# A change to a kernel

A Trainium2 kernel in raw Bass. Each change is traced through the code before it is run; then its result is given, and at the end why.

## The inputs

The reference program's inputs, by name, type and shape:

~~~text
x: float32 [8, 64, 512]
ctx_1024: float32 [8, 1601, 512]
mask_BxS2_bk0: bool [8, 1601]
L0_xattn_kv_gate: float32 []
L0_xattn_gamma_media: float32 [512]
L0_xattn_beta_media: float32 [512]
L0_xattn_gamma_lat: float32 [512]
L0_xattn_beta_lat: float32 [512]
L0_xattn_Wq: float32 [512, 512]
L0_xattn_Wk: float32 [512, 512]
L0_xattn_Wv: float32 [512, 512]
L0_xattn_Wout: float32 [512, 512]
L0_ffn_shared_w1: float32 [2048, 512]
L0_ffn_shared_w2: float32 [512, 2048]
L0_ffn_experts_w1: float32 [8, 2048, 512]
L0_ffn_experts_w2: float32 [8, 512, 2048]
L0_ffn_gate_w: float32 [8, 512]
~~~

## The kernel

This version passes the check below. Parts that the changes do not touch are left out, as marked.

~~~python
from contextlib import ExitStack
import concourse.bass as bass
from concourse import mybir
F32 = mybir.dt.float32
# ... lines 5 to 10 stand in the diff
P = 128
EPS = 1e-5
WEIGHT_SCALE = 256.0
UNSCALE = 1.0 / WEIGHT_SCALE
MASKED = -1e30
LOWEST = -3.0e38
def perceiver_kernel(nc, x, ctx_in, mask, kv_gate, gamma_media, beta_media, gamma_media_cols, gamma_lat, beta_lat,
                     wq, wk_t, wv, wout, w1, w2, gate_w_t, kv_latents, out):
    B, NQ, D = x.shape
    F = ctx_in.shape[1]
    HEADS = 8
    DH = D // HEADS
    DT = D // P
    TOK = B * NQ
    TT = TOK // P
    HQ_TILES = HEADS * NQ // P
# ... lines 27 to 34 left out
    CH = 416
    LAST = KEYS - (CHUNKS - 1) * CH
    LAST_MEDIA = LAST - NQ
    assert LAST <= 512 and FULL == 12 and DT == 4 and HQ_TILES == 4 and TT == 4
    es = ExitStack()
    first_half = ExitStack()
    with es:
        def keep(name, shape, dt):
            return es.enter_context(nc.sbuf_tensor(name, shape, dt))
        def sb(name, shape, dt):
            return first_half.enter_context(nc.sbuf_tensor(name, shape, dt))
        def sem(name):
            return es.enter_context(nc.semaphore(name))
        xres = keep("residual", [P, TT, D], F32)
        oT = [keep("heads_t_hi", [P, HQ_TILES, TOK], F16), keep("heads_t_lo", [P, HQ_TILES, TOK], F16)]
        ident = keep("ident", [P, P], F32)
# ... lines 51 to 54 left out
        pT = [[sb(f"probs_t{i}_{h}", [P, KT, P], F16) for h in ("hi", "lo")] for i in range(2)]
# ... lines 56 to 94 left out
        s_id, s_half, s_zero = sem("ident_ready"), sem("minus_half_ready"), sem("q_blockdiag_zeroed")
# ... lines 96 to 99 left out
        s_whi, s_wlo = sem("weights_hi"), sem("weights_lo")
# ... lines 101 to 127 left out
        def cells(t, last, tiles=range(KT)):
# ... lines 129 to 131 left out
        block = first_half.enter_context(nc.Block())
        @block.sync
        def _(sp):
            sp.dma_start(xres[:], x.rearrange("b n d -> (b n) d").rearrange("(t p) d -> p t d", p=P)).then_inc(s_xin, 16)
            sp.dma_start(wq_f, wq.rearrange("(t p) n -> p t n", p=P)).then_inc(s_wq, 16)
            sp.dma_start(wk_f, wk_t.rearrange("(t p) n -> p t n", p=P)).then_inc(s_wk, 16)
            sp.dma_start(wv_f, wv.rearrange("(t p) n -> p t n", p=P)).then_inc(s_wv, 16)
            sp.wait_ge(s_lat, 2 * TT)
            sp.dma_start(kv_latents.rearrange("(t p) d -> p t d", p=P), kvl).then_inc(s_kvst, 16)
            sp.wait_ge(s_kvst, 16)
            def load_batch(b, first):
                if first:
                    sp.wait_ge(s_whi, 3)
                    sp.wait_ge(s_wlo, 3)
                    sp.wait_ge(s_bk, 1)
                else:
                    sp.wait_ge(s_nh, KT * b)
                    sp.wait_ge(s_nl, KT * b)
                    sp.wait_ge(s_mf, b)
                bs = bass.ds(b, 1) if not isinstance(b, int) else slice(b, b + 1)
                sp.dma_start(xs[:, 0:FULL, :], ctx_in[bs, 0:FULL * P, :].rearrange("o (t p) d -> p (o t) d", p=P)).then_inc(s_ctx, 16)
                sp.dma_start(xs[0:REM, FULL, :], ctx_in[bs, FULL * P:F, :].rearrange("o p d -> (o p) d")).then_inc(s_ctx, 16)
                sp.dma_start(xs[0:NQ, LAT, :], kv_latents.rearrange("(b n) d -> b n d", n=NQ)[bs, :, :].rearrange("o p d -> (o p) d")).then_inc(s_ctx, 16)
                sp.dma_start(mask_u8[:, :], mask[bs, :].broadcast_to((P, F))).then_inc(s_mk, 16)
            load_batch(0, True)
            with sp.Fori(1, B) as b:
                load_batch(b, False)
        @block.gpsimd
        def _(pool):
            pool.dma_start(gl_bc, gamma_lat.broadcast_to((P, D))).then_inc(s_aff, 16)
            pool.dma_start(bl_bc, beta_lat.broadcast_to((P, D))).then_inc(s_aff, 16)
            pool.dma_start(gm_bc[:], gamma_media.broadcast_to((P, D))).then_inc(s_aff, 16)
            pool.dma_start(bm_bc[:], beta_media.broadcast_to((P, D))).then_inc(s_aff, 16)
            pool.dma_start(gm_col[:], gamma_media_cols).then_inc(s_aff, 16)
            pool.dma_start(gate_c[:], kv_gate.broadcast_to((P, 1))).then_inc(s_aff, 16)
            pool.memset(ident[:], 0.0).then_inc(s_id, 1)
            pool.memset(masked[:], MASKED).then_inc(s_half, 1)
            pool.memset(half[:], -0.5).then_inc(s_half, 1)
            pool.wait_ge(s_id, 1)
            pool.affine_select(out=ident[:], in_=ident[:], compare_op=ALU.not_equal, fill=1.0, base=0,
                               pattern=[[-1, P]], channel_multiplier=1).then_inc(s_id, 1)
            pool.wait_ge(s_half, 2)
            for n in range(2):
                pool.wait_ge(s_st, 3 * (n + 1))
                pool.tensor_tensor(rstd[:, 0:TT], mv[:, 0:TT, 1], half[:, 0:TT], ALU.pow).then_inc(s_rs, 1)
            def media_rstd(n):
                pool.wait_ge(s_ve, n)
                pool.tensor_tensor(rstd[:], mv[:, :, 1], half[:], ALU.pow).then_inc(s_rd, 1)
            def mask_bias(b1):
                pool.wait_ge(s_mk, b1 * 16)
                pool.tensor_tensor(pool_spare[:], masked[:], masked[:], ALU.add)
                pool.tensor_copy(mask_f[:], mask_u8[:]).then_inc(s_mc, 1)
                pool.wait_ge(s_mc, b1)
                pool.tensor_tensor(mask_f[:], mask_f[:], masked[:, 0:1].broadcast_to((P, F)), ALU.mult).then_inc(s_mf, 1)
            media_rstd(1)
            mask_bias(1)
            with pool.Fori(1, B) as b:
                media_rstd(b + 1)
                pool.wait_ge(s_sfree, CHUNKS * HQ_TILES * b)
                mask_bias(b + 1)
        @block.scalar
        def _(act):
# ... lines 194 to 196 left out
            split_hi(wqs[0], wq_f, WEIGHT_SCALE).then_inc(s_whi, 1)
            act.wait_ge(s_wk, 16)
            split_hi(wk[0][:], wk_f, WEIGHT_SCALE).then_inc(s_whi, 1)
            act.wait_ge(s_wv, 16)
            split_hi(wvs[0][:], wv_f, WEIGHT_SCALE).then_inc(s_whi, 1)
# ... lines 202 to 204 left out
            act.wait_ge(s_zero, 1)
# ... lines 206 to 212 left out
            def take(kind, b):
# ... lines 214 to 222 left out
                if kind[0] == "P":
                    dst = pT[kind[1] % 2][0]
                    if kind[2] < 3:
                        split_hi(dst[:, 4 * kind[2]:4 * kind[2] + 4, :], p[:].rearrange("p (k q) -> p k q", q=P)).then_inc(done, 1)
                    else:
                        split_hi(dst[0:REM, FULL, :], p[0:REM, 0:P])
                        split_hi(dst[0:NQ, LAT, :], p[0:NQ, P:2 * P]).then_inc(done, 1)
                elif kind[0] == "x":
                    i = kind[1]
                    if i < 12:
                        act.activation(xT[0][:, i % 4, (i // 4) * 512:(i // 4) * 512 + 512], p[:], ACT.Copy,
                                       scale=gm_col[:, i % 4:i % 4 + 1]).then_inc(done, 1)
                    elif i == 12:
                        for dt in range(DT):
                            last = act.activation(xT[0][:, dt, FULL * P:F], p[:, dt * REM:(dt + 1) * REM], ACT.Copy,
                                                  scale=gm_col[:, dt:dt + 1])
# ... lines 239 to 296 left out
        def _(dve):
# ... lines 298 to 377 left out
            def take(kind, b):
# ... lines 379 to 387 left out
                if kind[0] == "P":
                    hi, lo = pT[kind[1] % 2]
# ... lines 390 to 418 left out
            def chunk_max(t, c, b):
# ... lines 420 to 422 left out
                lo = c * CH
# ... lines 424 to 439 left out
            def attended(t, b):
# ... lines 441 to 452 left out
                dve.scalar_tensor_tensor(usb[:, 0, :], pul[:], unorm[:, 1:2], usb[:, 1, :], ALU.mult, ALU.add).then_inc(s_u, 1)
            def row_low(tiles, b):
                for k in tiles:
                    n = NQ if k == LAT else P
                    dve.wait_ge(s_nh, KT * b + k + 1)
                    dve.tensor_tensor(xn[1][0:n, k, :], xs[0:n, k, :], xn[0][0:n, k, :], ALU.subtract).then_inc(s_nl, 1)
            def normalise(tiles, n):
                dve.wait_ge(s_rd, n)
                for k in tiles:
                    dve.tensor_scalar(xs[:, k, :], xs[:, k, :], mv[:, k, 0:1], rstd[:, k:k + 1],
                                      ALU.subtract, ALU.mult).then_inc(s_norm, 1)
# ... lines 464 to 468 left out
            def batch(b, first, last):
                if not first:
                    attended(3, b - 1)
                dve.tensor_copy(qb_now[:], qb_all[:, bass.ds(b * HQ_TILES, HQ_TILES)]).then_inc(s_qbn, 1)
# ... lines 473 to 528 left out
        def _(pe):
            def product(out_, lhs, rhs, first, last):
                pe.matmul(out_, lhs[0], rhs[0], start=first, stop=False)
                pe.matmul(out_, lhs[0], rhs[1], start=False, stop=False)
                return pe.matmul(out_, lhs[1], rhs[0], start=False, stop=last)
# ... lines 534 to 539 left out
            pe.wait_ge(s_wlo, 1)
# ... lines 541 to 631 left out
            pe.wait_ge(s_wlo, 3)
# ... lines 633 to 666 left out
                attend_all(3)
            p_rounds = [[], [], [], []]
            batch(0, True, False)
            with pe.Fori(1, B - 1) as b:
                batch(b, False, False)
            batch(B - 1, False, True)
# ... lines 673 to 687 stand in the diff
    DT = D // P
    TOK = TT * P
    NQ = P // 2
# ... lines 691 to 754 stand in the diff
            for k, w in enumerate((w1, w2)):
                if not first:
                    sp.wait_ge(s_wh[k], NJ * s + j - 1)
                    sp.wait_ge(s_wlo[k], NJ * s + j - 1)
                sp.dma_start(wst[k][j % 2][:], w[sets, j].rearrange("o p t h -> p (o t) h")).then_inc(s_wl[k][j % 2], 16)
        for j in range(NJ):
            load(0, j, j < 2)
        with sp.Fori(1, NSETS) as s:
# ... lines 763 to 788 stand in the diff
            for b in range(2):
# ... lines 790 to 830 stand in the diff
        def layernorm(src, dst, ready, n, done):
            for i in range(TT):
                dve.wait_ge(ready, i + 1)
                last = dve.bn_stats(stats[:, i, :], src[:, i, :])
            last.then_inc(s_st, 1)
            dve.wait_ge(s_st, 3 * n + 1)
            for i in range(TT):
                last = dve.bn_aggr(mv[:, i, :], stats[:, i, :])
# ... lines 839 to 849 stand in the diff
                r = slice(NQ * b, NQ * b + NQ)
                last = dve.tensor_reduce(smax[r, i:i + 1], pb[i][r, r], AX.X, ALU.max, negate=True)
            last.then_inc(s_mx, 1)
        for i in range(TT):
            dve.wait_ge(s_ex, i + 1)
            dve.reciprocal(srec[:, i:i + 1], ssum[:, i:i + 1]).then_inc(s_rc, 1)
        for i in range(TT):
            dve.wait_ge(s_rc, i + 1)
# ... lines 858 to 874 stand in the diff
            dve.max_index(topi[:, i, :], top[:, i, :], logits[:, i, :]).then_inc(s_g3, 1)
# ... lines 876 to 926 stand in the diff
            pe.matmul(out_, lhs[0], rhs[0], start=first, stop=False)
            pe.matmul(out_, lhs[0], rhs[1], start=False, stop=False)
            return pe.matmul(out_, lhs[1], rhs[0], start=False, stop=last)
        pe.wait_ge(s_wol, 1)
        for i in range(TT):
            for t in range(DT):
                last = product(pb[i][:], [o[:, t, i * P:(i + 1) * P] for o in oT], [w[:, t, :] for w in wo], t == 0, t == DT - 1)
            last.then_inc(s_y, 1)
        for i in range(TT):
            pe.wait_ge(s_n2, i + 1)
            for dt in range(DT):
                last = pe.transpose(pb[4 + i][:, dt * P:(dt + 1) * P], x2n[:, i, dt * P:(dt + 1) * P], ident[:])
            last.then_inc(s_t2, 1)
        for i in range(TT):
            pe.wait_ge(s_c2, i + 1)
            pe.wait_ge(s_x1, i + 1)
            for dt in range(DT):
                last = pe.matmul(pb[i][:, 0:P], x2T[:, i, dt, :], x2T[:, i, dt, :], start=dt == 0, stop=dt == DT - 1)
            last.then_inc(s_ss, 1)
        for i in range(TT):
            pe.wait_ge(s_pn, i + 1)
            pe.matmul(pb[4 + i][:], pbd[:, i, :], x2n[:, i, :], start=True, stop=True).then_inc(s_so, 1)
        for i in range(TT):
            pe.wait_ge(s_n3, i + 1)
            for dt in range(DT):
                last = pe.transpose(pb[i][:, dt * P:(dt + 1) * P], x3n[:, i, dt * P:(dt + 1) * P], ident[:])
            last.then_inc(s_t3, 1)
        pe.wait_ge(s_wol, 2)
# ... lines 955 to 990 stand in the diff
    import numpy as np
    import concourse.bacc as bacc
    from concourse.bass_utils import run_bass_kernel_spmd
    nc = bacc.Bacc("TRN2", target_bir_lowering=False, num_devices=1)
    arrays = {}
# ... lines 996 to 998 left out
    D = x.shape[2]
    DT = D // P
    HC = 512
    w1 = np.concatenate([np.asarray(L0_ffn_shared_w1)[None], np.asarray(L0_ffn_experts_w1)])
    w2 = np.concatenate([np.asarray(L0_ffn_shared_w2)[None], np.asarray(L0_ffn_experts_w2)])
    sets, hidden, _ = w1.shape
    w1 = w1.reshape(sets, hidden // HC, HC, DT, P).transpose(0, 1, 4, 3, 2)
    w2 = w2.reshape(sets, D, hidden // HC, HC // P, P).transpose(0, 2, 4, 3, 1)
# ... lines 1007 to 1009 left out
    perceiver_kernel(
# ... lines 1011 to 1015 left out
        gamma_media=given("gamma_media", gamma_media.reshape(1, D)),
        beta_media=given("beta_media", np.asarray(L0_xattn_beta_media).reshape(1, D)),
        gamma_media_cols=given("gamma_media_cols", gamma_media.reshape(DT, P).T),
        gamma_lat=given("gamma_lat", np.asarray(L0_xattn_gamma_lat).reshape(1, D)),
# ... lines 1020 to 1023 left out
        wout=given("wout", np.asarray(L0_xattn_Wout)),
        w1=given("w1", w1),
# ... lines 1026 to 1032 left out
~~~

## The check

Each version is built for the chip and then run in the instruction-level simulator with its race detector on. The run must end, and the outputs must be finite and agree with the reference within bounds. A version can fail by a data race, a semaphore race, a deadlock, NaN or inf, wrong values, a read of memory that it has not written, or a refusal by the build. The simulator fills memory that was never written with NaN and refuses most reads of bytes that still belong to an earlier tile. The race detector takes semaphore waits and drains, with what follows from them, as order. Queue order serves between TensorE's matmuls and transposes, except in the row-tile case below; on another engine it does not order a compute instruction's write after an earlier compute instruction's read, whatever the distance. It also counts as data races, when nothing orders them, two engines on one PSUM bank and 32-partition quadrant, reads included; two matmuls from different row tiles of one tiling mode into one bank and quadrant; and two Pool instructions in which different Q7 cores both read or both write the same 16 partitions, the cores being counted from each operand's start partition. A wait on an engine's compute instruction covers its earlier compute instructions. Most reads of SBUF or PSUM bytes last written under another tensor's name are refused, padding included.

## Change 1, to the kernel above

~~~diff
--- before.py
+++ after.py
@@ -5,6 +5,7 @@
 F16 = mybir.dt.float16
 U8 = mybir.dt.uint8
 U32 = mybir.dt.uint32
+I32 = mybir.dt.int32
 ALU = mybir.AluOpType
 ACT = mybir.ActivationFunctionType
 AX = mybir.AxisListType
@@ -673,15 +674,6 @@
             give(("U", 3), B - 1)
             give(("V", 3), B - 1)
         first_half.close()
-        if w1 is None:
-            blk2 = es.enter_context(nc.Block())
-            s_dump = sem("dump")
-            @blk2.sync
-            def _(sp):
-                for h in range(2):
-                    sp.dma_start(out[h], oT[h][:]).then_inc(s_dump, 16)
-                sp.wait_ge(s_dump, 32)
-            return
         second_half(nc, es, xres, oT, ident, wout, w1, w2, gate_w_t, out)
 def second_half(nc, es, xres, oT, ident, wout, w1, w2, gate_w_t, out):
     TT, D = xres.shape[1], xres.shape[2]
@@ -691,64 +683,130 @@
     NSETS, NJ, _, _, HC = w1.shape
     HT = HC // P
     E = gate_w_t.shape[2]
+    assert NSETS == E + 1 and E % 2 == 0 and TOK % P == 0
     def sb(name, shape, dt):
         return es.enter_context(nc.sbuf_tensor(name, shape, dt))
     def sem(name):
         return es.enter_context(nc.semaphore(name))
-    wo_f = sb("wout_f32", [P, DT, D], F32)
-    wo = [sb("wout_hi", [P, DT, D], F16), sb("wout_lo", [P, DT, D], F16)]
+    CHUNK = 4 * HC
+    PARITY = NJ * 2 * 2 * CHUNK
+    wbuf = sb("weights_split", [P, 2 * PARITY], F16)
+    def split_weights(parity, j, k):
+        at = [(((parity * NJ + j) * 2 + k) * 2 + h) * CHUNK for h in range(2)]
+        return [wbuf[:, a:a + CHUNK].rearrange("p (t c) -> p t c", t=4) for a in at]
+    place = [PARITY]
+    def early(words, dt, parts):
+        n = words * (2 if dt == F32 else 1)
+        a = wbuf[:, place[0]:place[0] + n]
+        place[0] += n
+        return (a.bitcast(F32) if dt == F32 else a).rearrange("p (t c) -> p t c", t=parts)
+    wo_f = early(DT * D, F32, DT)
+    wo = [early(DT * D, F16, DT) for _ in range(2)]
+    x1 = early(TT * D, F32, TT)
+    x2n = early(TT * D, F32, TT)
+    x2T = early(TT * D, F32, TT).rearrange("p t (d q) -> p t d q", d=DT)
+    x3n = early(TT * D, F32, TT)
+    pbd = early(TT * P, F32, TT)
+    assert place[0] <= 2 * PARITY
+    place[0] = PARITY // 2
+    x3T = [early(DT * TOK, F16, DT) for _ in range(2)]
+    hT = [[early(HT * TOK, F16, HT) for _ in range(2)] for _ in range(2)]
+    hf = early(2 * TOK, F32, 2)
+    assert place[0] <= PARITY
+    x2 = xres
+    x3r = oT
     gw_f = sb("gate_w_f32", [P, DT, E], F32)
     gw = [sb("gate_w_hi", [P, DT, E], F16), sb("gate_w_lo", [P, DT, E], F16)]
-    x1 = sb("x_after_media", [P, TT, D], F32)
-    x2n = sb("x_self_norm", [P, TT, D], F32)
-    x2T = sb("x_self_norm_t", [P, TT, DT, P], F32)
-    acc = sb("x_after_self", [P, TT, D], F32)
-    x3n = sb("x_ffn_norm", [P, TT, D], F32)
-    x3T = [sb("x_ffn_t_hi", [P, DT, TOK], F16), sb("x_ffn_t_lo", [P, DT, TOK], F16)]
     stats = sb("stats2", [P, TT, 6], F32)
     mv = sb("mean_var2", [P, TT, 2], F32)
     rstd = sb("rstd2", [P, TT], F32)
     half = sb("minus_half2", [P, TT], F32)
-    pbd = sb("self_probs", [P, TT, P], F32)
     smax = sb("self_max", [P, TT], F32)
     ssum = sb("self_sum", [P, TT], F32)
     srec = sb("self_rec", [P, TT], F32)
-    iota8 = sb("iota8", [P, E], F32)
+    iota = sb("iota", [P, TOK], F32)
+    ident16 = sb("ident_f16", [P, P], F16)
+    before_f = sb("before_f32", [P, P], F32)
+    before = sb("before", [P, P], F16)
+    ones = sb("ones", [P, P], F16)
     logits = sb("gate_logits", [P, TT, E], F32)
     top = sb("top_values", [P, TT, 8], F32)
     topi = sb("top_index", [P, TT, 8], U32)
     topf = sb("top_index_f", [P, TT, 2], F32)
     gate = sb("gate_step", [P, TT, 4], F32)
-    gates = sb("gates", [P, TT, NSETS], F32)
-    g1hot = sb("gate_second", [P, TT, E], F32)
+    hot = [sb("first_choice", [P, TT, E], F32), sb("second_choice", [P, TT, E], F32)]
+    chosen = sb("chosen", [P, TT, E], F32)
+    chosen16 = sb("chosen_f16", [P, TT, E], F16)
+    gates = sb("gates", [P, TT, E], F32)
+    first_gate = sb("first_gate", [P, TT, E], F32)
+    gsplit = sb("gates_split", [P, TT, E, 2], F16)
+    slot = sb("slot", [P, TT, E], F32)
+    rank1 = sb("rank_step", [P, TT, E], F32)
+    PAD = 4
+    run = sb("block_sums", [1, 4, PAD + E], F32)
+    table = sb("counts", [1, E + E + 1], I32)
     wst = [[sb(f"w{k + 1}_f32_{i}", [P, 4, HC], F32) for i in range(2)] for k in range(2)]
-    wsp = [[[sb(f"w{k + 1}_{h}_{i}", [P, 4, HC], F16) for h in ("hi", "lo")] for i in range(2)] for k in range(2)]
-    hf = sb("hidden_f32", [P, 2, TOK], F32)
-    hT = [[sb(f"hidden_{h}_{i}", [P, HT, TOK], F16) for h in ("hi", "lo")] for i in range(2)]
+    sel = sb("selection", [P, TT, P], F16)
+    selT = sb("selection_t", [P, TOK], F16)
+    gnow = sb("gates_now", [P, TT, 2], F16)
+    gslot = sb("slot_gate", [P, 1], F32)
+    xb = [sb("block_x_hi", [P, DT, P], F16), sb("block_x_lo", [P, DT, P], F16)]
+    bf = sb("block_hidden_f32", [P, 2, HC], F32)
+    bT = [sb("block_hidden_hi", [P, NJ, HC], F16), sb("block_hidden_lo", [P, NJ, HC], F16)]
+    yb = [sb("block_y_hi", [P, D], F16), sb("block_y_lo", [P, D], F16)]
     pb = [es.enter_context(nc.psum_tensor(f"p_bank{i}", [P, 512], F32)) for i in range(8)]
+    p_y, p_t = pb[6], pb[7]
+    p_selT = p_t[:, 0:256].bitcast(F16)
+    p_gate = p_t[:, 256:257]
     s_wo, s_gw = sem("wout_loaded"), sem("gate_w_loaded")
     s_woh, s_wol = sem("wout_hi_ready"), sem("wout_lo_ready")
     s_y, s_x1 = sem("out_projected"), sem("x1_ready")
     s_half, s_zero, s_iota = sem("minus_half2_ready"), sem("self_probs_zeroed"), sem("iota_ready")
+    s_before, s_const = sem("before_ready"), sem("constants_f16")
     s_st, s_rs, s_n2 = sem("norm_stats"), sem("norm_rstd"), sem("self_norm_ready")
     s_t2, s_c2 = sem("self_transposed"), sem("self_t_ready")
     s_ss, s_mx, s_ex, s_pn = sem("self_scores"), sem("self_max_ready"), sem("self_exp"), sem("self_probs_ready")
-    s_so, s_acc, s_n3 = sem("self_out"), sem("x_after_self_ready"), sem("ffn_norm_ready")
+    s_so, s_x2, s_n3 = sem("self_out"), sem("x_after_self_ready"), sem("ffn_norm_ready")
     s_t3, s_h3, s_l3 = sem("ffn_transposed"), sem("ffn_t_hi"), sem("ffn_t_lo")
+    s_r3h, s_r3l = sem("ffn_rows_hi"), sem("ffn_rows_lo")
     s_lg, s_gt, s_ge = sem("gate_logits_product"), sem("gate_step_done"), sem("gate_exp")
-    s_gates = sem("gates_ready")
+    s_rk, s_rt = sem("ranks_product"), sem("routing_step")
+    s_cnt = sem("counts_ready")
     s_wl = [[sem(f"w{k + 1}_loaded{i}") for i in range(2)] for k in range(2)]
     s_wh = [sem(f"w{k + 1}_hi_ready") for k in range(2)]
     s_wlo = [sem(f"w{k + 1}_lo_ready") for k in range(2)]
     s_h, s_hf, s_hh, s_hl = sem("hidden_product"), sem("hidden_ready"), sem("hidden_hi"), sem("hidden_lo")
-    s_ye, s_yp = sem("ffn_added"), sem("ffn_product")
+    s_yp = sem("shared_product")
     s_out = sem("stored")
     s_rc = sem("self_reciprocal")
     s_g1, s_g2, s_g3, s_g4, s_g5 = (sem(f"gate_{n}") for n in ("logits", "top", "index", "weights", "onehot"))
+    s_sel, s_gp, s_tr, s_sc = sem("selection_ready"), sem("block_gathered"), sem("selection_transposed"), sem("block_scattered")
+    s_xh, s_xl = sem("block_x_hi_ready"), sem("block_x_lo_ready")
+    s_stc, s_gs = sem("selection_t_ready"), sem("slot_gate_ready")
+    s_bh, s_bf, s_bhh, s_bl = sem("block_hidden_product"), sem("block_hidden_ready"), sem("block_hidden_hi_ready"), sem("block_hidden_lo_ready")
+    s_by, s_yh, s_yl = sem("block_product"), sem("block_y_hi_ready"), sem("block_y_lo_ready")
+    s_ye = sem("ffn_added")
+    def all_blocks(eng, block):
+        eng.wait_ge(s_cnt, 1)
+        def expert(e, parity, last):
+            es_ = slice(e, e + 1) if isinstance(e, int) else bass.ds(e, 1)
+            eo_ = slice(E + e, E + e + 1) if isinstance(e, int) else bass.ds(E + e, 1)
+            count = eng.value_load(table[0:1, es_], min_val=0, max_val=TOK)
+            n0 = eng.value_load(table[0:1, eo_], min_val=0, max_val=2 * TOK // P + E)
+            block(e, 0, n0, parity, not last)
+            with eng.Fori(1, TOK // P) as k:
+                with eng.If(count > k * P):
+                    block(e, k, n0 + k, parity, False)
+        with eng.Fori(0, E // 2 - 1) as pair:
+            expert(pair * 2, 1, False)
+            expert(pair * 2 + 1, 0, False)
+        expert(E - 2, 1, False)
+        expert(E - 1, 0, True)
+        return eng.value_load(table[0:1, 2 * E:2 * E + 1], min_val=E, max_val=2 * TOK // P + E)
     block = es.enter_context(nc.Block())
     @block.sync
     def _(sp):
-        sp.dma_start(wo_f[:], wout.rearrange("(t p) n -> p t n", p=P)).then_inc(s_wo, 16)
+        sp.dma_start(wo_f, wout.rearrange("(t p) n -> p t n", p=P)).then_inc(s_wo, 16)
         sp.dma_start(gw_f[:], gate_w_t).then_inc(s_gw, 16)
         def load(s, j, first):
             sets = slice(s, s + 1) if isinstance(s, int) else bass.ds(s, 1)
@@ -763,26 +821,38 @@
             for j in range(NJ):
                 load(s, j, False)
         for i in range(TT):
-            sp.wait_ge(s_ye, TT * (NSETS - 1) + i + 1)
-            sp.dma_start(out.rearrange("b n d -> (b n) d")[i * P:(i + 1) * P, :], acc[:, i, :]).then_inc(s_out, 16)
+            sp.wait_ge(s_ye, i + 1)
+            sp.dma_start(out.rearrange("b n d -> (b n) d")[i * P:(i + 1) * P, :], x2[:, i, :]).then_inc(s_out, 16)
         sp.wait_ge(s_out, 16 * TT)
     @block.gpsimd
     def _(pool):
         pool.memset(half[:], -0.5).then_inc(s_half, 1)
-        pool.iota(iota8[:], [[1, E]], base=0, channel_multiplier=0, allow_small_or_imprecise_dtypes=True).then_inc(s_iota, 1)
-        pool.wait_ge(s_half, 1)
+        pool.memset(before_f[:], 1.0).then_inc(s_half, 1)
+        pool.iota(iota[:], [[1, TOK]], base=0, channel_multiplier=0, allow_small_or_imprecise_dtypes=True).then_inc(s_iota, 1)
+        pool.wait_ge(s_half, 2)
+        pool.affine_select(out=before_f[:], in_=before_f[:], compare_op=ALU.is_gt, fill=0.0, base=0,
+                           pattern=[[1, P]], channel_multiplier=-1).then_inc(s_before, 1)
         for n in range(2):
             pool.wait_ge(s_st, 3 * (n + 1))
             pool.tensor_tensor(rstd[:], mv[:, :, 1], half[:], ALU.pow).then_inc(s_rs, 1)
     @block.scalar
     def _(act):
+        def copy(out_, in_, scale=1.0):
+            return act.activation(out_, in_, ACT.Copy, scale=scale)
+        def high(s, j, k, parity, chunk, free=None):
+            act.wait_ge(s_wl[k][j % 2], 16 * (NJ // 2 * s + j // 2 + 1))
+            if free is not None:
+                act.wait_ge(*free)
+            copy(split_weights(parity, chunk, k)[0], wst[k][j % 2][:], WEIGHT_SCALE).then_inc(s_wh[k], 1)
         act.wait_ge(s_wo, 16)
-        act.activation(wo[0][:], wo_f[:], ACT.Copy, scale=WEIGHT_SCALE).then_inc(s_woh, 1)
+        copy(wo[0], wo_f, WEIGHT_SCALE).then_inc(s_woh, 1)
         act.wait_ge(s_gw, 16)
-        act.activation(gw[0][:], gw_f[:], ACT.Copy, scale=WEIGHT_SCALE).then_inc(s_woh, 1)
+        copy(gw[0][:], gw_f[:], WEIGHT_SCALE).then_inc(s_woh, 1)
+        high(0, 0, 0, 0, 0)
+        high(0, 0, 1, 0, 0)
         for i in range(TT):
             act.wait_ge(s_t2, i + 1)
-            act.activation(x2T[:, i, :, :], pb[4 + i][:].rearrange("p (t q) -> p t q", q=P), ACT.Copy).then_inc(s_c2, 1)
+            copy(x2T[:, i, :, :], pb[4 + i][:].rearrange("p (t q) -> p t q", q=P)).then_inc(s_c2, 1)
         act.wait_ge(s_zero, 1)
         for i in range(TT):
             act.wait_ge(s_mx, i + 1)
@@ -790,41 +860,92 @@
                 r = slice(NQ * b, NQ * b + NQ)
                 last = act.activation(pbd[r, i, r], pb[i][r, r], ACT.Exp, bias=smax[r, i:i + 1], accum_out=ssum[r, i:i + 1])
             last.then_inc(s_ex, 1)
+        high(0, 1, 0, 0, 1)
+        high(0, 1, 1, 0, 1)
         for i in range(TT):
             act.wait_ge(s_t3, i + 1)
-            act.activation(x3T[0][:, :, i * P:(i + 1) * P], pb[i][:].rearrange("p (t q) -> p t q", q=P), ACT.Copy).then_inc(s_h3, 1)
+            copy(x3T[0][:, :, i * P:(i + 1) * P], pb[i][:].rearrange("p (t q) -> p t q", q=P)).then_inc(s_h3, 1)
+        def hidden(j):
+            for ht in range(HT):
+                n = HT * j + ht
+                act.wait_ge(s_h, n + 1)
+                if n >= 2:
+                    act.wait_ge(s_hl, n - 1)
+                act.activation(hf[:, ht % 2, :], pb[4 + ht % 2][:], ACT.Silu, scale=UNSCALE).then_inc(s_hf, 1)
+        act.wait_ge(s_n3, TT)
+        hidden(0)
+        for i in range(TT):
+            copy(x3r[0][:, i, :], x3n[:, i, :]).then_inc(s_r3h, 1)
         act.wait_ge(s_gt, TT)
         act.activation(gate[:, :, 1], gate[:, :, 0], ACT.Exp).then_inc(s_ge, 1)
-        def high(k, s, j):
-            act.wait_ge(s_wl[k][j % 2], 16 * (NJ // 2 * s + j // 2 + 1))
-            if not (isinstance(s, int) and s == 0 and j < 2):
-                act.wait_ge(s_h if k == 0 else s_yp, 4 * (NJ * s + j - 1))
-            act.activation(wsp[k][j % 2][0][:], wst[k][j % 2][:], ACT.Copy, scale=WEIGHT_SCALE).then_inc(s_wh[k], 1)
-        def hidden(s, j):
-            for ht in range(HT):
-                n = HT * (NJ * s + j) + ht
-                act.wait_ge(s_h, n + 1)
-                if not (isinstance(s, int) and s == 0 and j == 0 and ht < 2):
-                    act.wait_ge(s_hl, n - 1)
-                act.activation(hf[:, ht % 2, :], pb[4 + ht % 2][:], ACT.Silu, scale=UNSCALE).then_inc(s_hf, 1)
-        def one_set(s):
-            for j in range(NJ):
-                high(0, s, j)
-                high(1, s, j)
-                hidden(s, j)
-        one_set(0)
-        with act.Fori(1, NSETS) as s:
-            one_set(s)
+        hidden(1)
+        high(0, 2, 0, 0, 0, (s_h, HT))
+        high(0, 2, 1, 0, 0, (s_yp, TT))
+        hidden(2)
+        high(0, 3, 0, 0, 1, (s_h, 2 * HT))
+        high(0, 3, 1, 0, 1, (s_yp, 2 * TT))
+        high(1, 0, 0, 1, 0)
+        high(1, 0, 1, 1, 0)
+        hidden(3)
+        for j in range(1, NJ):
+            high(1, j, 0, 1, j)
+            high(1, j, 1, 1, j)
+        def y_high(n):
+            act.wait_ge(s_by, n + 1)
+            act.wait_ge(s_gs, n + 1)
+            copy(yb[0][:], p_y[:], gslot[:, 0:1]).then_inc(s_yh, 1)
+        def block_(e, k, n, parity, prefetch):
+            def next_weights(*pieces):
+                if prefetch:
+                    for piece in pieces:
+                        high(e + 2, piece // 2, piece % 2, 1 - parity, piece // 2)
+            def silu(j):
+                act.wait_ge(s_bh, n * NJ + (j + 1))
+                if j >= 2:
+                    act.wait_ge(s_bl, n * NJ + (j - 1))
+                act.activation(bf[:, j % 2, :], pb[4 + j % 2][:], ACT.Silu, scale=UNSCALE).then_inc(s_bf, 1)
+                act.wait_ge(s_bf, n * NJ + (j + 1))
+                copy(bT[0][:, j, :], bf[:, j % 2, :]).then_inc(s_bhh, 1)
+            y_high(n)
+            act.wait_ge(s_gp, n * 2 + 1)
+            copy(xb[0][:], pb[4][:].rearrange("p (t q) -> p t q", q=P)).then_inc(s_xh, 1)
+            next_weights(0)
+            act.wait_ge(s_gs, n + 2)
+            act.wait_ge(s_sc, n + 1)
+            copy(selT[:], p_selT).then_inc(s_stc, 1)
+            silu(0)
+            next_weights(1, 2)
+            silu(1)
+            next_weights(3, 4)
+            silu(2)
+            next_weights(5)
+            silu(3)
+            next_weights(6, 7)
+        total = all_blocks(act, block_)
+        y_high(total)
     @block.vector
     def _(dve):
-        dve.memset(pbd[:], 0.0).then_inc(s_zero, 1)
-        dve.memset(gates[:, :, 0], UNSCALE)
+        def low(s, j, k, parity, chunk):
+            hi, lo = split_weights(parity, chunk, k)
+            dve.wait_ge(s_wh[k], NJ * s + j + 1)
+            for t in range(4):
+                last = dve.scalar_tensor_tensor(lo[:, t, :], wst[k][j % 2][:, t, :], WEIGHT_SCALE, hi[:, t, :], ALU.mult, ALU.subtract)
+            last.then_inc(s_wlo[k], 1)
+        dve.memset(pbd, 0.0).then_inc(s_zero, 1)
         dve.wait_ge(s_woh, 1)
         for t in range(DT):
             last = dve.scalar_tensor_tensor(wo[1][:, t, :], wo_f[:, t, :], WEIGHT_SCALE, wo[0][:, t, :], ALU.mult, ALU.subtract)
         last.then_inc(s_wol, 1)
         dve.wait_ge(s_woh, 2)
         dve.scalar_tensor_tensor(gw[1][:], gw_f[:], WEIGHT_SCALE, gw[0][:], ALU.mult, ALU.subtract).then_inc(s_wol, 1)
+        dve.memset(ones[:], 1.0)
+        dve.tensor_copy(ident16[:], ident[:])
+        dve.memset(gslot[:], 0.0).then_inc(s_gs, 1)
+        dve.memset(selT[:], 0.0)
+        dve.memset(run[:], 0.0)
+        dve.memset(table[:], 0)
+        dve.wait_ge(s_before, 1)
+        dve.tensor_copy(before[:], before_f[:]).then_inc(s_const, 1)
         for i in range(TT):
             dve.wait_ge(s_y, i + 1)
             dve.scalar_tensor_tensor(x1[:, i, :], pb[i][:], UNSCALE, xres[:, i, :], ALU.mult, ALU.add).then_inc(s_x1, 1)
@@ -839,11 +960,14 @@
             last.then_inc(s_st, 1)
             dve.wait_ge(s_st, 3 * n + 2)
             dve.tensor_scalar(mv[:, :, 1], mv[:, :, 1], EPS, None, ALU.add).then_inc(s_st, 1)
+            if n == 0:
+                low(0, 0, 0, 0, 0)
             dve.wait_ge(s_rs, n + 1)
             for i in range(TT):
                 dve.tensor_scalar(dst[:, i, :], src[:, i, :], mv[:, i, 0:1], rstd[:, i:i + 1],
                                   ALU.subtract, ALU.mult).then_inc(done, 1)
         layernorm(x1, x2n, s_x1, 0, s_n2)
+        low(0, 0, 1, 0, 0)
         for i in range(TT):
             dve.wait_ge(s_ss, i + 1)
             for b in range(2):
@@ -858,17 +982,28 @@
             dve.tensor_scalar(pbd[:, i, :], pbd[:, i, :], srec[:, i:i + 1], None, ALU.mult).then_inc(s_pn, 1)
         for i in range(TT):
             dve.wait_ge(s_so, i + 1)
-            dve.tensor_tensor(acc[:, i, :], pb[4 + i][:], x1[:, i, :], ALU.add).then_inc(s_acc, 1)
-        layernorm(acc, x3n, s_acc, 1, s_n3)
+            dve.tensor_tensor(x2[:, i, :], pb[4 + i][:], x1[:, i, :], ALU.add).then_inc(s_x2, 1)
+        layernorm(x2, x3n, s_x2, 1, s_n3)
+        low(0, 1, 0, 0, 1)
         for i in range(TT):
             c = slice(i * P, (i + 1) * P)
             dve.wait_ge(s_h3, i + 1)
             dve.tensor_tensor(x3T[1][:, :, c], pb[i][:].rearrange("p (t q) -> p t q", q=P), x3T[0][:, :, c], ALU.subtract).then_inc(s_l3, 1)
-        for i in range(TT):
-            dve.wait_ge(s_lg, i + 1)
-            dve.tensor_scalar(logits[:, i, :], pb[4 + i][:, 0:E], UNSCALE, None, ALU.mult).then_inc(s_g1, 1)
-        for i in range(TT):
-            dve.wait_ge(s_g1, i + 1)
+        def hidden(j):
+            for ht in range(HT):
+                n = HT * j + ht
+                dve.wait_ge(s_hf, n + 1)
+                if j >= 2:
+                    dve.wait_ge(s_yp, TT * (j - 1))
+                dve.tensor_copy(hT[j % 2][0][:, ht, :], hf[:, ht % 2, :]).then_inc(s_hh, 1)
+                dve.wait_ge(s_hh, n + 1)
+                dve.tensor_tensor(hT[j % 2][1][:, ht, :], hf[:, ht % 2, :], hT[j % 2][0][:, ht, :], ALU.subtract).then_inc(s_hl, 1)
+        dve.wait_ge(s_lg, 1)
+        dve.tensor_scalar(logits[:], p_y[:, 0:TT * E].rearrange("p (t e) -> p t e", e=E), UNSCALE, None, ALU.mult).then_inc(s_g1, 1)
+        hidden(0)
+        low(0, 1, 1, 0, 1)
+        for i in range(TT):
+            dve.wait_ge(s_g1, 1)
             dve.max(top[:, i, :], logits[:, i, :]).then_inc(s_g2, 1)
         for i in range(TT):
             dve.wait_ge(s_g2, i + 1)
@@ -876,51 +1011,103 @@
             dve.tensor_tensor(gate[:, i, 0:1], top[:, i, 1:2], top[:, i, 0:1], ALU.subtract).then_inc(s_gt, 1)
         dve.wait_ge(s_g3, TT)
         dve.tensor_copy(topf[:], topi[:, :, 0:2]).then_inc(s_g4, 1)
+        dve.wait_ge(s_iota, 1)
+        dve.wait_ge(s_g4, 1)
+        for i in range(TT):
+            for c in range(2):
+                last = dve.tensor_scalar(hot[c][:, i, :], iota[:, 0:E], topf[:, i, c:c + 1], None, ALU.is_equal)
+        last.then_inc(s_rt, 1)
+        dve.wait_ge(s_rt, 1)
+        dve.tensor_tensor(chosen[:], hot[0][:], hot[1][:], ALU.add).then_inc(s_rt, 1)
+        dve.wait_ge(s_rt, 2)
+        dve.tensor_copy(chosen16[:], chosen[:]).then_inc(s_rt, 1)
+        hidden(1)
+        for i in range(TT):
+            dve.wait_ge(s_r3h, i + 1)
+            dve.tensor_tensor(x3r[1][:, i, :], x3n[:, i, :], x3r[0][:, i, :], ALU.subtract).then_inc(s_r3l, 1)
         dve.wait_ge(s_ge, 1)
         dve.tensor_scalar(gate[:, :, 2], gate[:, :, 1], 1.0, None, ALU.add).then_inc(s_g4, 1)
         dve.wait_ge(s_g4, 2)
         dve.reciprocal(gate[:, :, 3], gate[:, :, 2]).then_inc(s_g4, 1)
         dve.wait_ge(s_g4, 3)
-        dve.tensor_scalar(gate[:, :, 2], gate[:, :, 3], UNSCALE, None, ALU.mult).then_inc(s_g4, 1)
+        dve.tensor_tensor(gate[:, :, 2], gate[:, :, 3], gate[:, :, 1], ALU.mult).then_inc(s_g4, 1)
         dve.wait_ge(s_g4, 4)
-        dve.tensor_tensor(gate[:, :, 3], gate[:, :, 2], gate[:, :, 1], ALU.mult).then_inc(s_g4, 1)
-        dve.wait_ge(s_g4, 5)
-        dve.wait_ge(s_iota, 1)
-        for i in range(TT):
-            dve.tensor_scalar(g1hot[:, i, :], iota8[:], topf[:, i, 1:2], gate[:, i, 3:4], ALU.is_equal, ALU.mult)
-            dve.tensor_scalar(gates[:, i, 1:1 + E], iota8[:], topf[:, i, 0:1], gate[:, i, 2:3], ALU.is_equal, ALU.mult).then_inc(s_g5, 1)
-        dve.wait_ge(s_g5, TT)
-        dve.tensor_tensor(gates[:, :, 1:1 + E], gates[:, :, 1:1 + E], g1hot[:], ALU.add).then_inc(s_gates, 1)
-        dve.wait_ge(s_gates, 1)
-        def low(k, s, j):
-            dve.wait_ge(s_wh[k], NJ * s + j + 1)
-            for t in range(4):
-                last = dve.scalar_tensor_tensor(wsp[k][j % 2][1][:, t, :], wst[k][j % 2][:, t, :], WEIGHT_SCALE,
-                                                wsp[k][j % 2][0][:, t, :], ALU.mult, ALU.subtract)
-            last.then_inc(s_wlo[k], 1)
-        def hidden(s, j):
-            for ht in range(HT):
-                n = HT * (NJ * s + j) + ht
-                dve.wait_ge(s_hf, n + 1)
-                if not (isinstance(s, int) and s == 0 and j < 2):
-                    dve.wait_ge(s_yp, TT * (NJ * s + j - 1))
-                dve.tensor_copy(hT[j % 2][0][:, ht, :], hf[:, ht % 2, :]).then_inc(s_hh, 1)
-                dve.wait_ge(s_hh, n + 1)
-                dve.tensor_tensor(hT[j % 2][1][:, ht, :], hf[:, ht % 2, :], hT[j % 2][0][:, ht, :], ALU.subtract).then_inc(s_hl, 1)
-        def one_set(s):
-            for j in range(NJ):
-                low(0, s, j)
-                low(1, s, j)
-                hidden(s, j)
-            sets = slice(s, s + 1) if isinstance(s, int) else bass.ds(s, 1)
-            for i in range(TT):
-                dve.wait_ge(s_yp, TT * (NJ * s + NJ - 1) + i + 1)
-                if not (isinstance(s, int) and s == 0):
-                    dve.wait_ge(s_ye, TT * (s - 1) + i + 1)
-                dve.scalar_tensor_tensor(acc[:, i, :], pb[i][:], gates[:, i, sets], acc[:, i, :], ALU.mult, ALU.add).then_inc(s_ye, 1)
-        one_set(0)
-        with dve.Fori(1, NSETS) as s:
-            one_set(s)
+        for i in range(TT):
+            last = dve.tensor_scalar(first_gate[:, i, :], hot[0][:, i, :], gate[:, i, 3:4], None, ALU.mult)
+        last.then_inc(s_g5, 1)
+        dve.wait_ge(s_g5, 1)
+        for i in range(TT):
+            last = dve.scalar_tensor_tensor(gates[:, i, :], hot[1][:, i, :], gate[:, i, 2:3], first_gate[:, i, :], ALU.mult, ALU.add)
+        last.then_inc(s_g5, 1)
+        dve.wait_ge(s_g5, 2)
+        dve.tensor_copy(gsplit[:, :, :, 0], gates[:]).then_inc(s_g5, 1)
+        dve.wait_ge(s_g5, 3)
+        dve.tensor_tensor(gsplit[:, :, :, 1], gates[:], gsplit[:, :, :, 0], ALU.subtract).then_inc(s_g5, 1)
+        dve.wait_ge(s_rk, 1)
+        dve.scalar_tensor_tensor(rank1[:], p_t[:, 0:TT * E].rearrange("p (t e) -> p t e", e=E), 1.0, chosen[:], ALU.add, ALU.mult).then_inc(s_rt, 1)
+        dve.wait_ge(s_rt, 4)
+        dve.tensor_scalar(slot[:], rank1[:], -1.0, None, ALU.add).then_inc(s_rt, 1)
+        counts = p_t[0:1, TT * E:(TT + 1) * E]
+        dve.tensor_copy(table[0:1, 0:E], counts)
+        dve.tensor_scalar(run[:, 3, PAD:], counts, P + 0.5, 1.0, ALU.is_gt, ALU.add).then_inc(s_rt, 1)
+        for i, k in enumerate((2, 3)):
+            dve.wait_ge(s_rt, 6 + i)
+            dst = run[:, 2 if k == 2 else 0, PAD:]
+            dve.scalar_tensor_tensor(dst, counts, k * P + 0.5, run[:, 3 if k == 2 else 2, PAD:], ALU.is_gt, ALU.add).then_inc(s_rt, 1)
+        for i in range(3):
+            a, b = i % 2, (i + 1) % 2
+            dve.wait_ge(s_rt, 8 + i)
+            dve.tensor_tensor(run[:, b, PAD:], run[:, a, PAD:], run[:, a, PAD - (1 << i):PAD + E - (1 << i)], ALU.add).then_inc(s_rt, 1)
+        dve.wait_ge(s_rt, 11)
+        dve.tensor_copy(table[0:1, E + 1:], run[:, 1, PAD:]).then_inc(s_cnt, 1)
+        low(0, 2, 0, 0, 0)
+        low(0, 2, 1, 0, 0)
+        hidden(2)
+        low(0, 3, 0, 0, 1)
+        low(0, 3, 1, 0, 1)
+        low(1, 0, 0, 1, 0)
+        low(1, 0, 1, 1, 0)
+        hidden(3)
+        for j in range(1, NJ):
+            low(1, j, 0, 1, j)
+            low(1, j, 1, 1, j)
+        def y_low(n):
+            dve.wait_ge(s_yh, n + 1)
+            dve.scalar_tensor_tensor(yb[1][:], p_y[:], gslot[:, 0:1], yb[0][:], ALU.mult, ALU.subtract).then_inc(s_yl, 1)
+        def block_(e, k, n, parity, prefetch):
+            def next_weights(*pieces):
+                if prefetch:
+                    for piece in pieces:
+                        low(e + 2, piece // 2, piece % 2, 1 - parity, piece // 2)
+            def hidden_low(j):
+                dve.wait_ge(s_bhh, n * NJ + (j + 1))
+                dve.tensor_tensor(bT[1][:, j, :], bf[:, j % 2, :], bT[0][:, j, :], ALU.subtract).then_inc(s_bl, 1)
+            experts = slice(e, e + 1) if isinstance(e, int) else bass.ds(e, 1)
+            slots = slice(0, P) if isinstance(k, int) else bass.ds(k * P, P)
+            dve.tensor_copy(gnow[:], gsplit[:, :, experts, :].rearrange("p t o h -> p t (o h)"))
+            dve.tensor_tensor(sel[:], iota[:, slots].rearrange("p (o c) -> p o c", o=1).broadcast_to((P, TT, P)),
+                              slot[:, :, experts].broadcast_to((P, TT, P)), ALU.is_equal).then_inc(s_sel, 1)
+            y_low(n)
+            dve.wait_ge(s_xh, n + 1)
+            dve.wait_ge(s_gp, n * 2 + 2)
+            dve.tensor_copy(xb[1][:], pb[5][:].rearrange("p (t q) -> p t q", q=P)).then_inc(s_xl, 1)
+            dve.wait_ge(s_tr, n + 1)
+            dve.wait_ge(s_yl, n + 1)
+            dve.tensor_copy(gslot[:], p_gate).then_inc(s_gs, 1)
+            next_weights(0)
+            hidden_low(0)
+            next_weights(1, 2)
+            hidden_low(1)
+            next_weights(3, 4)
+            hidden_low(2)
+            next_weights(5)
+            hidden_low(3)
+            next_weights(6, 7)
+        total = all_blocks(dve, block_)
+        y_low(total)
+        for i in range(TT):
+            dve.wait_ge(s_yp, NJ * TT + i + 1)
+            dve.scalar_tensor_tensor(x2[:, i, :], pb[i][:], UNSCALE, x2[:, i, :], ALU.mult, ALU.add).then_inc(s_ye, 1)
     @block.tensor
     def _(pe):
         def product(out_, lhs, rhs, first, last):
@@ -955,36 +1142,98 @@
         for i in range(TT):
             pe.wait_ge(s_l3, i + 1)
             for dt in range(DT):
-                last = product(pb[4 + i][:, 0:E], [v[:, dt, i * P:(i + 1) * P] for v in x3T], [g[:, dt, :] for g in gw], dt == 0, dt == DT - 1)
-            last.then_inc(s_lg, 1)
-        pe.wait_ge(s_g1, TT)
-        def hidden(s, j):
-            pe.wait_ge(s_wlo[0], NJ * s + j + 1)
+                last = product(p_y[:, i * E:(i + 1) * E], [v[:, dt, i * P:(i + 1) * P] for v in x3T], [g[:, dt, :] for g in gw], dt == 0, dt == DT - 1)
+        last.then_inc(s_lg, 1)
+        def hidden(j):
+            pe.wait_ge(s_wlo[0], j + 1)
             for ht in range(HT):
-                if not (isinstance(s, int) and s == 0 and j == 0 and ht < 2):
-                    pe.wait_ge(s_hf, HT * (NJ * s + j) + ht - 1)
+                n = HT * j + ht
+                if n >= 2:
+                    pe.wait_ge(s_hf, n - 1)
+                w = split_weights(0, j % 2, 0)
                 for dt in range(DT):
-                    last = product(pb[4 + ht % 2][:], [w[:, dt, ht * P:(ht + 1) * P] for w in wsp[0][j % 2]], [v[:, dt, :] for v in x3T], dt == 0, dt == DT - 1)
+                    last = product(pb[4 + ht % 2][:], [v[:, dt, ht * P:(ht + 1) * P] for v in w], [v[:, dt, :] for v in x3T], dt == 0, dt == DT - 1)
                 last.then_inc(s_h, 1)
-        def output(s, j):
-            pe.wait_ge(s_wlo[1], NJ * s + j + 1)
-            pe.wait_ge(s_hl, HT * (NJ * s + j) + HT)
+        def output(j):
+            pe.wait_ge(s_wlo[1], j + 1)
+            pe.wait_ge(s_hl, HT * j + HT)
+            w = split_weights(0, j % 2, 1)
             for i in range(TT):
-                if j == 0 and not (isinstance(s, int) and s == 0):
-                    pe.wait_ge(s_ye, TT * (s - 1) + i + 1)
                 for ht in range(HT):
-                    last = product(pb[i][:], [h[:, ht, i * P:(i + 1) * P] for h in hT[j % 2]], [w[:, ht, :] for w in wsp[1][j % 2]],
+                    last = product(pb[i][:], [h[:, ht, i * P:(i + 1) * P] for h in hT[j % 2]], [v[:, ht, :] for v in w],
+                                   j == 0 and ht == 0, False)
+                last.then_inc(s_yp, 1)
+        hidden(0)
+        hidden(1)
+        output(0)
+        pe.wait_ge(s_const, 1)
+        pe.wait_ge(s_rt, 3)
+        for i in range(TT):
+            for t in range(i):
+                pe.matmul(p_t[:, i * E:(i + 1) * E], ones[:], chosen16[:, t, :], start=t == 0, stop=False)
+            pe.matmul(p_t[:, i * E:(i + 1) * E], before[:], chosen16[:, i, :], start=i == 0, stop=True)
+        for t in range(TT):
+            last = pe.matmul(p_t[:, TT * E:(TT + 1) * E], ones[:], chosen16[:, t, :], start=t == 0, stop=t == TT - 1)
+        last.then_inc(s_rk, 1)
+        pe.wait_ge(s_g1, 1)
+        pe.matmul(p_y[:], selT[:, 0:P], selT[:], start=True, stop=True).then_inc(s_by, 1)
+        for j in range(2, NJ):
+            hidden(j)
+            output(j - 1)
+        output(NJ - 1)
+        def scatter(n, final):
+            pe.wait_ge(s_yl, n + 1)
+            for i in range(TT):
+                for h in range(2):
+                    last = pe.matmul(pb[i][:], selT[:, i * P:(i + 1) * P], yb[h][:], start=False, stop=final and h == 1)
+                if final:
+                    last.then_inc(s_yp, 1)
+            if not final:
+                last.then_inc(s_sc, 1)
+        def block_(e, k, n, parity, prefetch):
+            def b_hidden(j):
+                if isinstance(k, int):
+                    pe.wait_ge(s_wlo[0], (e + 1) * NJ + (j + 1))
+                if j >= 2:
+                    pe.wait_ge(s_bf, n * NJ + (j - 1))
+                w = split_weights(parity, j, 0)
+                for ht in range(HT):
+                    for dt in range(DT):
+                        last = product(pb[4 + j % 2][:, ht * P:(ht + 1) * P], [v[:, dt, ht * P:(ht + 1) * P] for v in w],
+                                       [v[:, dt, :] for v in xb], dt == 0, dt == DT - 1)
+                last.then_inc(s_bh, 1)
+            def b_output(j):
+                if isinstance(k, int):
+                    pe.wait_ge(s_wlo[1], (e + 1) * NJ + (j + 1))
+                pe.wait_ge(s_bl, n * NJ + (j + 1))
+                w = split_weights(parity, j, 1)
+                for ht in range(HT):
+                    last = product(p_y[:], [v[:, j, ht * P:(ht + 1) * P] for v in bT], [v[:, ht, :] for v in w],
                                    j == 0 and ht == 0, j == NJ - 1 and ht == HT - 1)
-                last.then_inc(s_yp, 1)
-        def one_set(s):
-            hidden(s, 0)
+                if j == NJ - 1:
+                    last.then_inc(s_by, 1)
+            pe.wait_ge(s_sel, n + 1)
+            for h in range(2):
+                for dt in range(DT):
+                    for i in range(TT):
+                        last = pe.matmul(pb[4 + h][:, dt * P:(dt + 1) * P], x3r[h][:, i, dt * P:(dt + 1) * P], sel[:, i, :],
+                                         start=i == 0, stop=i == TT - 1)
+                last.then_inc(s_gp, 1)
+            for i in range(TT):
+                pe.transpose(p_selT[:, i * P:(i + 1) * P], sel[:, i, :], ident16[:])
+            for i in range(TT):
+                for h in range(2):
+                    last = pe.matmul(p_gate, sel[:, i, :], gnow[:, i, h:h + 1], start=i == 0 and h == 0, stop=i == TT - 1 and h == 1)
+            last.then_inc(s_tr, 1)
+            scatter(n, False)
+            pe.wait_ge(s_xl, n + 1)
+            b_hidden(0)
             for j in range(1, NJ):
-                hidden(s, j)
-                output(s, j - 1)
-            output(s, NJ - 1)
-        one_set(0)
-        with pe.Fori(1, NSETS) as s:
-            one_set(s)
+                b_hidden(j)
+                b_output(j - 1)
+            b_output(NJ - 1)
+        total = all_blocks(pe, block_)
+        scatter(total, True)
 def kernel(x, ctx_1024, mask_BxS2_bk0, L0_xattn_kv_gate, L0_xattn_gamma_media, L0_xattn_beta_media, L0_xattn_gamma_lat,
            L0_xattn_beta_lat, L0_xattn_Wq, L0_xattn_Wk, L0_xattn_Wv, L0_xattn_Wout, L0_ffn_shared_w1, L0_ffn_shared_w2,
            L0_ffn_experts_w1, L0_ffn_experts_w2, L0_ffn_gate_w):
~~~

### Trace

1. Hunks, in order.
   - `I32` is added, and the `w1 is None` dump is removed with its own semaphore.
   - `wbuf` [P, 2*PARITY] F16 replaces `wsp` and hosts early tensors. `x2 = xres`, `x3r = oT`.
   - Routing tensors, block tensors and `p_y`/`p_t` (banks 6 and 7) are new. `all_blocks` loops over experts with counts loaded from `table`.
   - SP: the output comes from `x2`, waiting `s_ye >= i + 1`. Pool: `before_f` and a wider `iota`.
   - ACT and DVE: the shared set runs in line, then `block_`. PE: ranks, a dummy product into `p_y`, gather, transpose, scatter, expert products.

2. Space and overlays. TT=DT=HT=4, D=TOK=HC=512; the explicit `hidden(3)` fits NJ=4, and 8-wide top values fit E=8. CHUNK=2048, PARITY=32768, so `wbuf` is 131072 bytes.
   - The first early run is six areas of 4096 plus pbd's 1024 = 25600 halfwords, under 32768. The second is 4096+8192+2048 = 14336, under 16384.
   - Per partition: xres, oT, ident 16896; wbuf 131072; wst 32768; iota through yb 21760; small ones about 2312. That makes 204808, against about 208 KiB usable. Lines 51 to 54 could add kept tensors, but they are left out.

3. Do weights land on live early data? Parity 0 chunks 0 and 1 end at 16384, where x3T begins.
   - Parity 1 chunk 0 covers wo_f and wo. ACT writes it after `(s_yp, 2 * TT)`, behind PE's projection; `s_hl` waits cover DVE's reads of wo_f.
   - Chunk 2 includes x3n, which ACT itself read in `copy(x3r[0][:, i, :], x3n[:, i, :])`. Queue order would not protect that read. DVE waits `s_r3h, i + 1` before `hidden(2)`, and ACT's `hidden(3)` waits `s_hl` up to 14, so the read is ordered first.
   - x1, x2n, x2T and pbd have their last readers behind the same waits.

4. Shared set. `high(0, 2, 0, 0, 0, (s_h, HT))` reuses chunk 0 after PE's four hidden products; its k=1 twin waits `s_yp >= 4`.
   - Is there a cycle? `output(0)` needs `s_hl >= 4` from DVE `hidden(0)`, which precedes `low(0, 2, ...)`. ACT's gate Exp needs `s_gt`, also after `hidden(0)`; DVE waits for `s_ge` only after `hidden(1)`, but ACT issues the Exp before its own. PE waits `s_rt >= 3`, which DVE reaches before `hidden(1)`.
   - `high(1, 0, ...)` needs load (1,0), which needs three hi and three lo splits per k; `low(0, 2, ...)` supplies the third. No cycle appears.

5. Routing. `before_f` keeps 1 where c - p > 0, so `before` counts earlier tokens; `ones` adds earlier tiles.
   - Each start in `p_t` clears bits, but only after the preceding column group has finished, so data remain.
   - `s_rt`: hot 1, chosen 2, chosen16 3, rank1 4, slot 5, run[3] 6, run[2] 7, run[0] 8, scan 9, 10, 11. All waits match.
   - `run` memset precedes `s_const`, which PE awaits before `s_rk`; the later DVE overwrite is ordered.
   - A count of 129 gives run 2, and `count > k * P` admits k=1; a count of 128 gives 1. `table[E]` stays zero, `table[E+1:]` holds inclusive sums, so n0 is the exclusive sum and index 2E the total, between 8 and 16.

6. First block, n=0. PE's dummy uses a zeroed selT, ordered by `s_const`, and overwrites the logits after `s_g1`. `s_by`=1 and `s_gs`=1, so ACT's `y_high(0)` yields zeros with no unwritten read.
   - DVE makes `sel`, then `y_low(0)` after `s_yh`, so the two readers of bank 6 never coincide.
   - PE waits `s_sel >= 1`, gathers to banks 4 and 5, transposes into `p_t`. The gate lies at byte 1024, just after the 512 F16 elements of `p_selT`. Transposes carry F16 in and out, as PSUM requires of a transpose on this chip.

7. Does anybody await `s_stc`? No printed line does. PE's next scatter waits `s_yl`, behind `s_yh`, which ACT increments in the following block after the selT copy, so that wait covers it.
   - Overwriting selT waits `s_sc >= n + 1`, after the old scatter. ACT's bank 7 read waits `s_gs >= n + 2`, after DVE's read of `p_gate`. The next transposes follow PE's `s_bl` waits, themselves behind later ACT work.

8. Middle block, say n=5: `silu(2)` waits `s_bl >= 21`, the low part of j=0, before reusing bf slot 0.
   - `b_hidden(2)` waits `s_bf >= 21`, so bank 4 has been read. `b_hidden(0)` waits `s_xl`, which follows `s_xh`, so both gather banks have been read.
   - The next gather follows `b_output(3)` with `s_bl >= 24`. `sel` and `gnow` are rewritten only after DVE's earlier `s_tr` wait; `gslot` after `s_yl`. yb[0] is rewritten after `s_by`, behind the scatter.

9. Prefetch. Expert 0 uses parity 1 (set 1) and fetches set 2 into parity 0. ACT's first piece follows `s_gp >= 2n + 1`, behind all earlier PE use of that parity, including x3T and hT.
   - Load (s,2) needs one split of the new set, supplied by pieces 0 and 1. SP, ACT and DVE walk the pieces in the same order. Expert 6 fetches set 8 to parity 0; expert 7 fetches none. Blocks with k > 0 reuse weights already awaited at k=0.

10. Scatter and end. Banks 0 to 3 get one start per bank, in `output(0)`; scatters add with start False and nothing else clears them. Each block's result is scattered in the following block with its own selT.
   - `scatter(total, True)` waits `s_yl >= total + 1`, fed by `y_low(total)`. `s_yp` then goes 17 to 20, matching `NJ * TT + i + 1`.
   - Shared and expert sums both carry 256, and the final UNSCALE removes it; the gates no longer contain UNSCALE, consistently. The final x2 update is ordered before the DMA by `s_ye`.

11. Weighing. No fault follows from the printed lines. The riskiest access is PE's read of selT without `s_stc`, closed by `pe.wait_ge(s_yl, n + 1)` through `s_yh`. What remains uncertain is whether the build accepts the nested register loops with `If` and the hidden kept tensors; the Trainium skill does not say whether the build accepts those loops. The forecast is that the version passes.

Verdict before the run: it passes the check (chance of passing: 77 in 100).

### Result

The version passed the check.

## Why change 1 passed

A near version failed with a data race:

~~~text
PsumBankConflict: PSUM bank conflict (core 0): Activation READ(p_bank7) and the earlier DVE READ(p_bank7) both use PSUM bank 7, partitions 0-31, and nothing orders them: the earlier instruction is DVE instruction #1919 and engine Activation is only synchronized with DVE instructions through #1917.
Prior Instruction I-5672 : DVE TensorCopy wait:S[block_y_lo_ready]>=R[DVE_tmp_5659] out=[dt.float32@slot_gate_set:[[1, 128], [1, 1]]] in=[dt.float32@p_bank7_set+256:[[512, 128], [1, 1]]]  update:S[slot_gate_ready]++1
[cut]
~~~

From that version to this one:

~~~diff
--- before.py
+++ after.py
@@ -911,5 +911,5 @@
             copy(xb[0][:], pb[4][:].rearrange("p (t q) -> p t q", q=P)).then_inc(s_xh, 1)
             next_weights(0)
-            act.wait_ge(s_tr, n + 1)
+            act.wait_ge(s_gs, n + 2)
             act.wait_ge(s_sc, n + 1)
             copy(selT[:], p_selT).then_inc(s_stc, 1)
~~~

The easiest break is bank 7, which holds both `p_selT` and `p_gate`. In each block ScalarE reads the first for `copy(selT[:], p_selT)` and VectorE reads the second for `dve.tensor_copy(gslot[:], p_gate)`. The columns differ, but the bank and the quadrants are the same.

`act.wait_ge(s_gs, n + 2)` keeps them apart. The memset of `gslot` gives `s_gs` 1 and block n's gate copy raises it to n + 2, so ScalarE starts only after that copy has completed. PE's transposes are still covered, because VectorE passed `dve.wait_ge(s_tr, n + 1)` before that copy.

The near version had `act.wait_ge(s_tr, n + 1)` there. Both engines then waited on PE for these reads, and neither waited on the other's read of bank 7. The message names the earlier read, the DVE TensorCopy at `p_bank7_set+256` that updates `slot_gate_ready`; it is #1919, while Activation was synchronized only through #1917. The Activation instruction's own line is cut, but `copy(selT[:], p_selT)` is ScalarE's only read of bank 7 in a block, so it is the other party.

The rule is in the message and the check: two engines on one bank and quadrant need order, reads included. The PSUM page of the Trainium skill agrees, having measured ScalarE reads against VectorE reads raising the collision error on trn2. This kernel on a chip: not run.

The trace in hindsight. The forecast was right. Step 7 decided it: "ACT's bank 7 read waits `s_gs >= n + 2`, after DVE's read of `p_gate`" is exactly the order that the near version lacked. For n=0 the wait is 2, which is the memset's 1 plus the block's own 1, so it cannot pass early.

Step 11 ranked the read of `selT` without `s_stc` as riskiest; its closure through `s_yl` and `s_yh` holds, though the near run broke at the bank 7 pair.

Step 2's total of 204808 recounts, but it leaves out the unprinted lines 51 to 54. Step 11's doubts, whether the build takes the nested register loops with `If` and whether the kept tensors fit, are settled by the pass.

To carry over. When a change packs two results into one PSUM bank and lets ScalarE read one and VectorE the other, check that one reader waits on the other's completion; a shared wait on the TensorE producer leaves the two reads unordered.
